# Finer interleaving of group preparation with the adder convolution: four D feature slots, half-tile blur, per-tap q sums, and one shared buffer for integer and bf16 q

A Trainium2 kernel in raw Bass, reviewed for correctness before it was run.

## The reference

~~~python
import numpy as np
import jax
import jax.numpy as jnp
def _softmax(x, axis=-1):
    return jax.nn.softmax(x, axis=axis)
def _gelu(x):
    return jax.nn.gelu(x, approximate=True)
def _silu(x):
    return jax.nn.silu(x)
def _sigmoid(x):
    return jax.nn.sigmoid(x)
def _layernorm(x, axis=-1, eps=1e-5):
    m = jnp.mean(x, axis=axis, keepdims=True)
    v = jnp.var(x, axis=axis, keepdims=True)
    return (x - m) / jnp.sqrt(v + eps)
def _scatter_add(tgt, idx, src, axis=0):
    return tgt.at[idx].add(src)
def _segment_sum(src, seg, n):
    return jax.ops.segment_sum(src, seg, n)
kernel_name = 'mk_conv_preact_d2_conv_nchw32_b2112d'
def setup_inputs(seed: int = 0):
    np.random.seed(seed)
    _w = jnp.asarray
    def _rec_inputs():
        import jax
        import jax.numpy as jnp
        _gk = jax.random.key(seed)
        x = -4.117e-05 + 1 * jax.random.normal(jax.random.fold_in(_gk, 1), (8, 32, 512, 512), jnp.float32)
        return x
    x = _rec_inputs()
    def _L0_conv_setup():
        import jax, jax.numpy as jnp
        import numpy as np
        KSIZE = 5
        SIGMA = 1.0
        def _gauss_kernel1d(k: int, sigma: float) -> jnp.ndarray:
            half = (k - 1) * 0.5
            xs = np.linspace(-half, half, k)
            pdf = np.exp(-0.5 * (xs / sigma) ** 2)
            return jnp.asarray(pdf / pdf.sum(), dtype=jnp.float32)
        key = jax.random.key(seed)
        x = jax.random.normal(key, (16, 32, 512, 512), dtype=jnp.float32)
        return {'x': x}
    _L0_conv_all = _L0_conv_setup()
    _L0_conv_in = {k: v for k, v in _L0_conv_all.items() if k in ()}
    del _L0_conv_all
    def _L1_conv_setup():
        import jax, jax.numpy as jnp
        import numpy as np
        NUM_BITS = 8
        QMIN = -2.0 ** (NUM_BITS - 1) + 1.0
        QMAX = 2.0 ** (NUM_BITS - 1) - 1.0
        RUN_MIN, RUN_MAX = (-1.0, 1.0)
        KERNEL, STRIDE, PAD = (3, 1, 1)
        _scale_in = max(max(abs(RUN_MAX), abs(RUN_MIN)) / QMAX, 1e-08)
        INPUT_SCALE = float(2.0 ** np.round(np.log2(_scale_in)))
        def _ste_quant(x, scale):
            xs = x / scale
            return xs + jax.lax.stop_gradient(jnp.round(jnp.clip(xs, QMIN, QMAX)) - xs)
        def _weight_scale(w):
            s = jnp.maximum(jnp.maximum(jnp.abs(jnp.max(w)), jnp.abs(jnp.min(w))) / QMAX, 1e-08)
            return 2.0 ** jnp.round(jnp.log2(s))
        def _adder2d(qx, qw):
            N = qx.shape[0]
            Cout = qw.shape[0]
            patches = jax.lax.conv_general_dilated_patches(qx, (KERNEL, KERNEL), (STRIDE, STRIDE), [(PAD, PAD), (PAD, PAD)])
            _, K, Ho, Wo = patches.shape
            pr = patches.reshape(N, K, Ho * Wo)
            wf = qw.reshape(Cout, K)
            def per_out(wk):
                return -jnp.sum(jnp.abs(pr - wk[None, :, None]), axis=1)
            out = jax.lax.map(jax.checkpoint(per_out), wf)
            return jnp.transpose(out, (1, 0, 2)).reshape(N, Cout, Ho, Wo)
        key = jax.random.key(seed)
        kx, kw = jax.random.split(key)
        x = jax.random.normal(kx, (16, 32, 128, 128), dtype=jnp.float32)
        weight = jax.random.normal(kw, (32, 32, 3, 3), dtype=jnp.float32)
        return {'x': x, 'weight': weight}
    _L1_conv_all = _L1_conv_setup()
    _L1_conv_in = {k: v for k, v in _L1_conv_all.items() if k in ('weight', )}
    del _L1_conv_all
    return {
        "x": x,
        "L1_conv_weight": _L1_conv_in["weight"],
    }
def reference(x, L1_conv_weight):
    import jax
    import jax.numpy as jnp
    def _L0_conv_ref(x):
        import jax, jax.numpy as jnp
        import numpy as np
        KSIZE = 5
        SIGMA = 1.0
        def _gauss_kernel1d(k: int, sigma: float) -> jnp.ndarray:
            half = (k - 1) * 0.5
            xs = np.linspace(-half, half, k)
            pdf = np.exp(-0.5 * (xs / sigma) ** 2)
            return jnp.asarray(pdf / pdf.sum(), dtype=jnp.float32)
        t, z, h, w = x.shape
        k1 = _gauss_kernel1d(KSIZE, SIGMA)
        pad = KSIZE // 2
        xn = x.reshape(t * z, 1, h, w)
        xp = jnp.pad(xn, ((0, 0), (0, 0), (pad, pad), (pad, pad)), mode='reflect')
        kh = k1.reshape(1, 1, 1, KSIZE)
        kv = k1.reshape(1, 1, KSIZE, 1)
        dn = ('NCHW', 'OIHW', 'NCHW')
        out = jax.lax.conv_general_dilated(xp, kh, (1, 1), 'VALID', dimension_numbers=dn)
        out = jax.lax.conv_general_dilated(out, kv, (1, 1), 'VALID', dimension_numbers=dn)
        return out.reshape(t, z, h, w)
    def _L1_conv_ref(x, weight):
        import jax, jax.numpy as jnp
        import numpy as np
        NUM_BITS = 8
        QMIN = -2.0 ** (NUM_BITS - 1) + 1.0
        QMAX = 2.0 ** (NUM_BITS - 1) - 1.0
        RUN_MIN, RUN_MAX = (-1.0, 1.0)
        KERNEL, STRIDE, PAD = (3, 1, 1)
        _scale_in = max(max(abs(RUN_MAX), abs(RUN_MIN)) / QMAX, 1e-08)
        INPUT_SCALE = float(2.0 ** np.round(np.log2(_scale_in)))
        def _ste_quant(x, scale):
            xs = x / scale
            return xs + jax.lax.stop_gradient(jnp.round(jnp.clip(xs, QMIN, QMAX)) - xs)
        def _weight_scale(w):
            s = jnp.maximum(jnp.maximum(jnp.abs(jnp.max(w)), jnp.abs(jnp.min(w))) / QMAX, 1e-08)
            return 2.0 ** jnp.round(jnp.log2(s))
        def _adder2d(qx, qw):
            N = qx.shape[0]
            Cout = qw.shape[0]
            patches = jax.lax.conv_general_dilated_patches(qx, (KERNEL, KERNEL), (STRIDE, STRIDE), [(PAD, PAD), (PAD, PAD)])
            _, K, Ho, Wo = patches.shape
            pr = patches.reshape(N, K, Ho * Wo)
            wf = qw.reshape(Cout, K)
            def per_out(wk):
                return -jnp.sum(jnp.abs(pr - wk[None, :, None]), axis=1)
            out = jax.lax.map(jax.checkpoint(per_out), wf)
            return jnp.transpose(out, (1, 0, 2)).reshape(N, Cout, Ho, Wo)
        qx = _ste_quant(x, INPUT_SCALE)
        s_w = jax.lax.stop_gradient(_weight_scale(weight))
        qw = _ste_quant(weight, s_w)
        q_out = _adder2d(qx, qw)
        ys = q_out * INPUT_SCALE
        deq = jnp.clip(jnp.round(q_out), -2.0 ** 31 + 1, 2.0 ** 31 - 1) * INPUT_SCALE
        return ys + jax.lax.stop_gradient(deq - ys)
    def _gn(v, G=16, eps=1e-5):
        B_, C_, H_, W_ = v.shape
        g = v.reshape(B_, G, C_ // G, H_, W_)
        m = jnp.mean(g, axis=(2, 3, 4), keepdims=True)
        s = jnp.var(g, axis=(2, 3, 4), keepdims=True)
        return ((g - m) / jnp.sqrt(s + eps)).reshape(v.shape)
    def _ln_c(v, eps=1e-6):
        m = jnp.mean(v, axis=1, keepdims=True)
        s = jnp.var(v, axis=1, keepdims=True)
        return (v - m) / jnp.sqrt(s + eps)
    def _ln_t(v, eps=1e-5):
        m = jnp.mean(v, axis=-1, keepdims=True)
        s = jnp.var(v, axis=-1, keepdims=True)
        return (v - m) / jnp.sqrt(s + eps)
    def _to_tokens(v):
        B_, C_, H_, W_ = v.shape
        return v.reshape(B_, C_, H_ * W_).transpose(0, 2, 1)
    def _from_tokens(t, like):
        B_, C_, H_, W_ = like.shape
        return t.transpose(0, 2, 1).reshape(B_, C_, H_, W_)
    x = x + _L0_conv_ref(_gn(x))
    x = x + _L1_conv_ref(_gn(x), L1_conv_weight)
    return x
_drawn_inputs = setup_inputs
def setup_inputs(seed=0):
    import zlib
    import numpy as np
    out = dict(_drawn_inputs(seed))
    spreads = {}
    factors = {'L1_conv_weight': 2.744}
    for name, (base, spread) in spreads.items():
        noise = np.random.default_rng([zlib.crc32(name.encode()), seed]).standard_normal(out[name].shape)
        drawn = base * np.exp(spread * noise) if base else spread * noise
        out[name] = jnp.asarray(drawn.astype(out[name].dtype))
    for name, factor in factors.items():
        out[name] = (out[name] * factor).astype(out[name].dtype)
    return out
~~~

## The kernel before

This version passed the check below.

~~~python
import concourse.bass as bass
from concourse import mybir
from contextlib import ExitStack
import numpy as np
F32 = mybir.dt.float32
BF16 = mybir.dt.bfloat16
I32 = mybir.dt.int32
I16 = mybir.dt.int16
ALU = mybir.AluOpType
ACT = mybir.ActivationFunctionType
AX = mybir.AxisListType.X
P = 128
N_IMG, C, H, W = 8, 32, 512, 512
BANDS = 4
GROUP_C = 2
TILES = GROUP_C * BANDS
N_GROUPS = N_IMG * C // GROUP_C
XP = W + 4
QP = W + 2
ROWS = 16
CHUNKS = P // ROWS
N_CHUNKS = N_IMG * CHUNKS
FU = 8
TAPS = 9
FEAT = ROWS * QP
XT = (ROWS + 2) * QP
QUAD = 4
RPB = ROWS // QUAD
UNIT_COLS = RPB * W
MAKERS = "DDDADDDA"
N_D, N_A = MAKERS.count("D"), MAKERS.count("A")
D_SLOTS, A_SLOTS = 3, 2
AHEAD = C // GROUP_C + 2
EPS = 1e-5
Q_SCALE = 128.0
QMAX = 127.0
MAGIC = 1.5 * 2.0 ** 23
def blur_taps():
    at = np.linspace(-2.0, 2.0, 5)
    pdf = np.exp(-0.5 * at ** 2)
    return (pdf / pdf.sum()).astype(np.float32)
def shape_constants():
    k = blur_taps().astype(np.float64)
    own = np.zeros((3, P, P))
    for kind in range(3):
        for out in range(P):
            for d in range(-2, 3):
                row = out + d
                if row < 0:
                    if kind != 0:
                        continue
                    row = -row
                if row > P - 1:
                    if kind != 2:
                        continue
                    row = 2 * (P - 1) - row
                own[kind, row, out] += k[d + 2]
    blur = np.stack([own * k[s] for s in range(3)]).transpose(2, 0, 1, 3).reshape(P, 9 * P)
    halo = np.zeros((2, 5, 2, P))
    for s in range(5):
        for r in range(2):
            for out in range(P):
                above, below = (r - 2) - out, P + r - out
                if -2 <= above <= 2:
                    halo[0, s, r, out] = k[above + 2] * k[s]
                if -2 <= below <= 2:
                    halo[1, s, r, out] = k[below + 2] * k[s]
    halo_m = np.zeros((P, P))
    halo_m[:20] = halo.reshape(20, P)
    ident = np.eye(P)
    mean = np.full((P, P), 1.0 / P)
    sel = np.zeros((BANDS, C, FU + 1, FU, BANDS))
    for b in range(BANDS):
        for f in range(FU):
            sel[b, :, f, f, b] = (-2.0 if MAKERS[f] == "D" else -1.0) / Q_SCALE
            if MAKERS[f] == "D":
                sel[b, :, FU, f, b] = 1.0 / Q_SCALE
    band_sum = np.zeros((BANDS, C, QUAD, FU, BANDS))
    for b in range(BANDS):
        band_sum[b, :, :, :, b] = 1.0
    pick = np.zeros((QUAD, FU, BANDS, FU))
    for f in range(FU):
        if MAKERS[f] == "D":
            pick[:, f, :, f] = 1.0 / Q_SCALE
    return np.concatenate([blur, halo_m, ident, mean, band_sum.reshape(P, P), sel.reshape(P, (FU + 1) * 32),
                           pick.reshape(P, FU)], axis=1).astype(np.float32)
CONST_COLS = 9 * P + 4 * P + (FU + 1) * 32 + FU
def build(nc, x, weight, consts, out):
    taps = blur_taps().astype(np.float64)
    blur_sum = float(taps.sum() ** 2)
    x1_dram = nc.dram_tensor("x1_scratch", (N_IMG, C, H, W), F32, kind="Internal").ap()
    q_dram = nc.dram_tensor("q_scratch", (N_IMG * C, H + 2, QP), BF16, kind="Internal").ap()
    x_tiles = x.rearrange("n c (b k) w -> k (n c b) w", k=P)
    x1_tiles_v = x1_dram.rearrange("n c (b k) w -> k (n c b) w", k=P)
    x1_rows = x1_dram.rearrange("n c (b k) w -> (n c b) (k w)", k=P)
    out_rows = out.rearrange("n c (b k) w -> (n c b) (k w)", k=P)
    q_flat = q_dram.rearrange("c r w -> c (r w)")
    ctx = ExitStack()
    with ctx:
        def sb(name, shape, dt):
            return ctx.enter_context(nc.sbuf_tensor(name, shape, dt))
        def sem(name):
            return ctx.enter_context(nc.semaphore(name))
        xt = sb("xt", [P, 2 * XT], BF16)
        feat_d = sb("feat_d", [P, D_SLOTS, FEAT], BF16)
        feat_a = sb("feat_a", [P, A_SLOTS, FEAT], BF16)
        res = sb("res", [P, UNIT_COLS], F32)
        qw = sb("qw", [P, C * TAPS], F32)
        neg_qw = sb("neg_qw", [P, C * TAPS], F32)
        sel = sb("sel", [P, FU + 1, 32], BF16)
        bias = sb("bias", [P, C // FU], F32)
        xin = sb("xin", [P, TILES, XP], F32)
        halo = sb("halo", [20, BANDS, W], F32)
        q_int = sb("q_int", [P, TILES, W], I16)
        q_out = sb("q_out", [P, TILES, QP], BF16)
        cst = sb("cst", [P, CONST_COLS], F32)
        centre = sb("centre", [P, 3, P], F32)
        stats6 = sb("stats6", [P, TILES, 6], F32)
        stats = sb("stats", [P, 2], F32)
        moment = sb("moment", [P, 2], F32)
        sp = sb("sp", [P, 8], F32)
        wsum = sb("wsum", [P, C], F32)
        small = sb("small", [P, 8], F32)
        wrow = sb("wrow", [1, P], F32)
        ones_row = sb("ones_row", [1, P], F32)
        picked = sb("picked", [P, C // FU, FU], F32)
        blur_m = cst[:, 0:9 * P].rearrange("p (s k m) -> p s k m", s=3, k=3)
        halo_m = cst[0:20, 9 * P:10 * P]
        ident = cst[:, 10 * P:11 * P]
        mean_m = cst[:, 11 * P:12 * P]
        band_sum = cst[:, 12 * P:13 * P]
        sel_f32 = cst[:, 13 * P:13 * P + (FU + 1) * 32]
        pick = cst[:, 13 * P + (FU + 1) * 32:CONST_COLS]
        sums = ctx.enter_context(nc.psum_tensor("sums", [P, UNIT_COLS], F32))
        blurred = ctx.enter_context(nc.psum_tensor("blurred", [P, 4, W], F32))
        xt_loaded = sem("xt_loaded")
        feat_d_ready, feat_a_ready = sem("feat_d_ready"), sem("feat_a_ready")
        feat_d_free, feat_a_free = sem("feat_d_free"), sem("feat_a_free")
        sums_free = sem("sums_free")
        res_loaded, out_stored = sem("res_loaded"), sem("out_stored")
        x_loaded, reflected, halo_loaded = sem("x_loaded"), sem("reflected"), sem("halo_loaded")
        tiles_seen, part_stats, group_sum, sum_copied = sem("tiles_seen"), sem("part_stats"), sem("group_sum"), sem("sum_copied")
        spread_ready, coefs_ready, pool_step = sem("spread_ready"), sem("coefs_ready"), sem("pool_step")
        tile_blurred, x1_ready, x1_stored = sem("tile_blurred"), sem("x1_ready"), sem("x1_stored")
        q_int_ready, q_ready, q_stored = sem("q_int_ready"), sem("q_ready"), sem("q_stored")
        cst_loaded, w_loaded, border_clear, border_stored = sem("cst_loaded"), sem("w_loaded"), sem("border_clear"), sem("border_stored")
        passed = sem("passed")
        setup_v, setup_t, neg_ready = sem("setup_v"), sem("setup_t"), sem("neg_ready")
        block = ctx.enter_context(nc.Block())
        def wait_counted(engine, semaphore, count):
            engine.wait_ge(semaphore, count)
            engine.sem_inc(passed, 1)
        @block.sync
        def _(sync):
            def load_x(g):
                sync.dma_start(xin[:, :, 2:2 + W], x_tiles[:, bass.ds(g * TILES, TILES), :]).then_inc(x_loaded, 16)
            def load_halo(ch):
                t = ch * BANDS
                for s in range(5):
                    sync.dma_start(halo[2 * s:2 * s + 2, 1:4, :], xin[P - 2:P, t:t + 3, s:s + W]).then_inc(halo_loaded, 16)
                    sync.dma_start(halo[10 + 2 * s:12 + 2 * s, 0:3, :], xin[0:2, t + 1:t + 4, s:s + W]).then_inc(halo_loaded, 16)
            def halo_first(g):
                wait_counted(sync, reflected, 4 * g + 4)
                load_halo(0)
            def halo_second(g):
                wait_counted(sync, tile_blurred, 8 * g + 4)
                load_halo(1)
            def store_x1(g):
                wait_counted(sync, x1_ready, 4 * g + 4)
                sync.dma_start(x1_tiles_v[:, bass.ds(g * TILES, TILES), :], xin[:, :, 2:2 + W]).then_inc(x1_stored, 16)
            def next_x(g, following):
                wait_counted(sync, q_int_ready, g + 1)
                wait_counted(sync, x1_stored, 16 * g + 16)
                load_x(following)
            def store_q(g):
                wait_counted(sync, q_ready, g + 1)
                for ch in range(GROUP_C):
                    sync.dma_start(q_dram[bass.ds(g * GROUP_C + ch, 1), 1:1 + H, :].rearrange("c (b k) w -> k (c b) w", k=P),
                                   q_out[:, ch * BANDS:(ch + 1) * BANDS, :]).then_inc(q_stored, 16)
            def load_chunk(k):
                img, part, slot = k // CHUNKS, k % CHUNKS, k % 2
                for b in range(BANDS):
                    sync.dma_start(xt[C * b:C * b + C, bass.ds(slot * XT, XT)],
                                   q_flat[bass.ds(img * C, C), bass.ds(part * FEAT + b * P * QP, XT)]).then_inc(xt_loaded, 16)
            def unit_rows(rows, k, quarter, j):
                return rows[bass.ds((k // CHUNKS) * (C * BANDS) + quarter * 32, 32),
                            bass.ds((k % CHUNKS) * (ROWS * W) + j * UNIT_COLS, UNIT_COLS)]
            def load_res(k, quarter):
                for j in range(QUAD):
                    sync.dma_start(res[32 * j:32 * j + 32, :], unit_rows(x1_rows, k, quarter, j)).then_inc(res_loaded, 16)
            def store_unit(k, quarter, unit):
                wait_counted(sync, sums_free, unit + 2)
                for j in range(QUAD):
                    sync.dma_start(unit_rows(out_rows, k, quarter, j), res[32 * j:32 * j + 32, :]).then_inc(out_stored, 16)
                wait_counted(sync, out_stored, (unit + 1) * (16 * QUAD))
            sync.dma_start(cst[:, :], consts).then_inc(cst_loaded, 16)
            for b in range(BANDS):
                sync.dma_start(qw[C * b:C * b + C, :].rearrange("c (f t) -> c f t", t=TAPS),
                               weight.rearrange("f c a b -> c f (a b)")).then_inc(w_loaded, 16)
            load_x(0)
            sync.wait_ge(border_clear, 1)
            for img in range(N_IMG):
                sync.dma_start(q_dram[img * C:img * C + C, 0:H + 2:H + 1, :], q_out[0:C, 0:2, :]).then_inc(border_stored, 16)
            sync.wait_ge(border_stored, 16 * N_IMG)
            with sync.Fori(0, AHEAD) as g:
                halo_first(g)
                halo_second(g)
                store_x1(g)
                next_x(g, g + 1)
                store_q(g)
                wait_counted(sync, q_stored, 32 * g + 32)
            load_chunk(0)
            def iteration(k, half, prep):
                unit = 4 * k + 2 * half
                g = 2 * k + half + AHEAD
                load_res(k, 2 * half)
                if prep:
                    halo_first(g)
                    halo_second(g)
                store_unit(k, 2 * half, unit)
                load_res(k, 2 * half + 1)
                if prep:
                    store_x1(g)
                    next_x(g, (g + 1) % N_GROUPS)
                    store_q(g)
                    wait_counted(sync, q_stored, 32 * g + 32)
                store_unit(k, 2 * half + 1, unit + 1)
            def chunks(first, last, prep, prefetch):
                with sync.Fori(first, last) as k:
                    if prefetch:
                        wait_counted(sync, xt_loaded, 64 * k + 64)
                        load_chunk(k + 1)
                    with sync.Fori(0, 2) as half:
                        iteration(k, half, prep)
            with_prep = (N_GROUPS - AHEAD) // 2
            chunks(0, with_prep, True, True)
            chunks(with_prep, N_CHUNKS - 1, False, True)
            chunks(N_CHUNKS - 1, N_CHUNKS, False, False)
            sync.wait_ge(x_loaded, 16 * (N_GROUPS + 1))
        @block.gpsimd
        def _(pool):
            n_steps = [0]
            def step(ins):
                n_steps[0] += 1
                ins.then_inc(pool_step, 1)
            def reflect(g):
                wait_counted(pool, x_loaded, 16 * g + 16)
                for dst, src in ((0, 4), (1, 3), (W + 2, W), (W + 3, W - 1)):
                    nc.gpsimd.tensor_copy(xin[:, :, dst:dst + 1], xin[:, :, src:src + 1]).then_inc(reflected, 1)
            SPREAD_STEPS, ROOT_STEPS = 2, 14
            PER_GROUP = 2 * (SPREAD_STEPS + ROOT_STEPS) + 3 + 1
            def chain(base, instructions, done):
                for n, make in enumerate(instructions):
                    if n:
                        wait_counted(pool, pool_step, base + n)
                    ins = make()
                    if n < len(instructions) - 1:
                        ins.then_inc(pool_step, 1)
                    else:
                        ins.then_inc(done, 1)
            d, v, y, t, std = (sp[:, n:n + 1] for n in (0, 1, 2, 3, 4))
            scale, shift = sp[:, 5:6], sp[:, 6:7]
            mul = lambda o, a, b: (lambda: nc.gpsimd.tensor_tensor(o, a, b, ALU.mult))
            madd = lambda o, a, m, b: (lambda: nc.gpsimd.tensor_scalar(o, a, m, b, ALU.mult, ALU.add))
            add = lambda o, a, b: (lambda: nc.gpsimd.tensor_tensor(o, a, b, ALU.add))
            newton = [mul(t, y, y), mul(t, t, v), madd(t, t, -0.5, 1.5), mul(y, y, t)]
            spread = [lambda: nc.gpsimd.tensor_tensor(d, stats[:, 0:1], moment[:, 0:1], ALU.subtract),
                      mul(d, d, d), add(d, d, stats[:, 1:2])]
            root = [madd(v, moment[:, 1:2], 1.0, EPS),
                    madd(y.bitcast(I32), v.bitcast(I32), -0.5, 1597463007.0)] + 3 * newton
            first = root + [mul(std, v, y), mul(t, moment[:, 0:1], y), madd(shift, t, -blur_sum, 0.0), madd(scale, y, 1.0, 0.0),
                            lambda: nc.gpsimd.tensor_scalar(centre[:, :, :], ident.rearrange("p (a m) -> p a m", a=1).broadcast_to([P, 3, P]),
                                                            std, None, ALU.mult),
                            add(centre[:, :, :], centre[:, :, :], blur_m[:, 2, :, :])]
            second = root + [madd(scale, y, Q_SCALE, 0.0), mul(t, moment[:, 0:1], scale), madd(shift, t, -1.0, 0.0)]
            n_spread, n_first, n_second = len(spread) - 1, len(first) - 1, len(second) - 1
            per_group = 2 * n_spread + n_first + n_second
            def prep(g):
                reflect(g)
                at = g * per_group
                wait_counted(pool, part_stats, 2 * g + 1)
                wait_counted(pool, sum_copied, 4 * g + 1)
                chain(at, spread, spread_ready)
                at = at + n_spread
                wait_counted(pool, sum_copied, 4 * g + 2)
                chain(at, first, coefs_ready)
                at = at + n_first
                wait_counted(pool, sum_copied, 4 * g + 3)
                chain(at, spread, spread_ready)
                at = at + n_spread
                wait_counted(pool, sum_copied, 4 * g + 4)
                chain(at, second, coefs_ready)
            pool.wait_ge(cst_loaded, 16)
            with pool.Fori(0, N_GROUPS) as g:
                prep(g)
        @block.scalar
        def _(act):
            def x1_pair(g, n):
                if n == 0:
                    act.wait_ge(coefs_ready, 2 * g + 1)
                act.wait_ge(tile_blurred, 8 * g + 2 * n + 2)
                nc.scalar.activation(xin[:, 2 * n:2 * n + 2, 2:2 + W], blurred[:, 2 * (n % 2):2 * (n % 2) + 2, :], ACT.Identity,
                                     bias=sp[:, 6:7], scale=sp[:, 5:6]).then_inc(x1_ready, 1)
            def quantise(g):
                act.wait_ge(coefs_ready, 2 * g + 2)
                nc.scalar.activation(q_int[:, :, :], xin[:, :, 2:2 + W], ACT.Identity,
                                     bias=sp[:, 6:7], scale=sp[:, 5:6]).then_inc(q_int_ready, 1)
            with act.Fori(0, AHEAD) as g:
                for n in range(4):
                    x1_pair(g, n)
                quantise(g)
            act.wait_ge(neg_ready, 1)
            def iteration(k, half, prep):
                g = 2 * k + half + AHEAD
                source = act.snap((k % 2) * XT)
                step = 0
                for u in range(2):
                    made = act.snap((4 * k + 2 * half + u) * (TAPS * N_A))
                    wcol = act.snap((2 * half + u) * (FU * TAPS))
                    for tap in range(TAPS):
                        a = 0
                        for f in range(FU):
                            if MAKERS[f] == "A":
                                act.wait_ge(feat_a_free, made + tap * N_A + a + 1)
                                nc.scalar.activation(feat_a[:, a % A_SLOTS, :], xt[:, bass.ds(source + (tap // 3) * QP, FEAT)], ACT.Abs,
                                                     bias=neg_qw[:, bass.ds(wcol + f * TAPS + tap, 1)]).then_inc(feat_a_ready, 1)
                                a += 1
                            if f % 4 == 3:
                                if prep and step in (14, 17, 20, 23):
                                    x1_pair(g, (step - 14) // 3)
                                if prep and step == 34:
                                    quantise(g)
                                step += 1
            def chunks(first, last, prep):
                with act.Fori(first, last) as k:
                    with act.Fori(0, 2) as half:
                        act.wait_ge(xt_loaded, 64 * k + 64)
                        iteration(k, half, prep)
            with_prep = (N_GROUPS - AHEAD) // 2
            chunks(0, with_prep, True)
            chunks(with_prep, N_CHUNKS, False)
        @block.vector
        def _(dve):
            dve.sem_inc(sums_free, 1)
            nc.vector.memset(halo[:, :, :], 0.0)
            nc.vector.memset(ones_row[:, :], 1.0)
            nc.vector.memset(q_out[:, :, :], 0.0).then_inc(border_clear, 1)
            n = [0]
            def chained(ins):
                n[0] += 1
                ins.then_inc(setup_v, 1)
                dve.wait_ge(setup_v, n[0])
            dve.wait_ge(w_loaded, 16 * BANDS)
            dve.wait_ge(cst_loaded, 16)
            chained(nc.vector.tensor_copy(sel[:, :, :].rearrange("p f m -> p (f m)"), sel_f32))
            chained(nc.vector.tensor_reduce(small[:, 0:1], qw[:, :], AX, ALU.max))
            chained(nc.vector.tensor_reduce(small[:, 1:2], qw[:, :], AX, ALU.min))
            chained(nc.vector.tensor_scalar(small[:, 1:2], small[:, 1:2], -1.0, None, ALU.mult))
            nc.vector.tensor_tensor(small[:, 2:3], small[:, 0:1], small[:, 1:2], ALU.max).then_inc(setup_v, 1)
            n[0] += 1
            dve.wait_ge(setup_t, 1)
            chained(nc.vector.tensor_reduce(wrow[:, 0:1], blurred[0:1, 0, 0:P], AX, ALU.max))
            chained(nc.vector.tensor_scalar(wrow[:, 0:1], wrow[:, 0:1], float(np.float32(1.0 / QMAX)), 1e-8, ALU.mult, ALU.max))
            chained(nc.vector.tensor_scalar(wrow[:, 0:1], wrow[:, 0:1], float(np.float32(2.0 ** 0.5)), None, ALU.mult))
            chained(nc.vector.tensor_scalar(wrow[:, 1:2].bitcast(I32), wrow[:, 0:1].bitcast(I32), 0x7F800000, None, ALU.bitwise_and))
            nc.vector.reciprocal(wrow[:, 2:3], wrow[:, 1:2]).then_inc(setup_v, 1)
            n[0] += 1
            dve.wait_ge(setup_t, 2)
            chained(nc.vector.tensor_copy(small[:, 3:4], blurred[:, 1, 0:1]))
            chained(nc.vector.tensor_scalar(qw[:, :], qw[:, :], small[:, 3:4], QMAX, ALU.mult, ALU.min))
            chained(nc.vector.tensor_scalar(qw[:, :], qw[:, :], -QMAX, MAGIC, ALU.max, ALU.add))
            chained(nc.vector.tensor_scalar(qw[:, :], qw[:, :], MAGIC, None, ALU.subtract))
            nc.vector.tensor_scalar(neg_qw[:, :], qw[:, :], -1.0, None, ALU.mult).then_inc(neg_ready, 1)
            nc.vector.tensor_reduce(wsum[:, :], qw[:, :].rearrange("p (f t) -> p f t", t=TAPS), AX, ALU.add).then_inc(setup_v, 1)
            n[0] += 1
            SETUP_WSUM = n[0]
            dve.wait_ge(setup_t, 3)
            chained(nc.vector.tensor_tensor(picked[:, :, :], blurred[:, 2, 0:C].rearrange("p (a f) -> p a f", f=FU),
                                            pick.rearrange("p (a f) -> p a f", a=1).broadcast_to([P, C // FU, FU]), ALU.mult))
            chained(nc.vector.tensor_reduce(bias[:, :], picked[:, :, :], AX, ALU.add))
            def see_tiles(first, last, seen=None):
                for i in range(first, last):
                    ins = nc.vector.bn_stats(stats6[:, i, :], xin[:, i, 2:2 + W])
                if seen is not None:
                    ins.then_inc(tiles_seen, 1)
                    wait_counted(dve, tiles_seen, seen)
                    nc.vector.bn_aggr(stats[:, :], stats6[:, :, :].rearrange("p t s -> p (t s)")).then_inc(part_stats, 1)
            def x_stats_first(g):
                dve.wait_ge(x_loaded, 16 * g + 16)
                see_tiles(0, 4)
            def x_stats_second(g):
                see_tiles(4, 8, 2 * g + 1)
            def x1_stats(g, pair):
                dve.wait_ge(x1_ready, 4 * g + pair + 1)
                see_tiles(2 * pair, 2 * pair + 2, 2 * g + 2 if pair == 3 else None)
            def copy_sum(g, n):
                dve.wait_ge(group_sum, 4 * g + n + 1)
                nc.vector.tensor_copy(moment[:, n % 2:n % 2 + 1], blurred[:, n % 2, 0:1]).then_inc(sum_copied, 1)
            def clip_q(g):
                dve.wait_ge(q_int_ready, g + 1)
                nc.vector.tensor_scalar(q_out[:, :, 1:1 + W], q_int[:, :, :], -QMAX, QMAX, ALU.max, ALU.min).then_inc(q_ready, 1)
            with dve.Fori(0, AHEAD) as g:
                x_stats_first(g)
                x_stats_second(g)
                copy_sum(g, 0)
                copy_sum(g, 1)
                for pair in range(4):
                    x1_stats(g, pair)
                copy_sum(g, 2)
                copy_sum(g, 3)
                clip_q(g)
            def finish(unit, quarter):
                dve.wait_ge(feat_a_free, (unit + 1) * (TAPS * N_A) + A_SLOTS)
                dve.wait_ge(res_loaded, (unit + 1) * (16 * QUAD))
                nc.vector.scalar_tensor_tensor(out=res[:, :], in0=sums[:, :], scalar=bias[:, bass.ds(quarter, 1)], in1=res[:, :],
                                               op0=ALU.add, op1=ALU.add).then_inc(sums_free, 1)
            def prep_step(g, step):
                if step == 1:
                    x_stats_first(g)
                if step == 2:
                    x_stats_second(g)
                if step in (5, 8, 28, 31):
                    copy_sum(g, (5, 8, 28, 31).index(step))
                if step in (16, 19, 22, 25):
                    x1_stats(g, (step - 16) // 3)
                if step == 35:
                    clip_q(g)
            def iteration(k, half, prep):
                g = 2 * k + half + AHEAD
                source = dve.snap((k % 2) * XT)
                step = 0
                for u in range(2):
                    unit = 4 * k + 2 * half + u
                    made = dve.snap(unit * (TAPS * N_D))
                    wcol = dve.snap((2 * half + u) * (FU * TAPS))
                    for tap in range(TAPS):
                        d = 0
                        for f in range(FU):
                            if MAKERS[f] == "D":
                                dve.wait_ge(feat_d_free, made + tap * N_D + d + 1)
                                nc.vector.tensor_scalar(feat_d[:, d % D_SLOTS, :], xt[:, bass.ds(source + (tap // 3) * QP, FEAT)],
                                                        qw[:, bass.ds(wcol + f * TAPS + tap, 1)], None, ALU.max).then_inc(feat_d_ready, 1)
                                d += 1
                            if tap == 0 and d == D_SLOTS and MAKERS[f] == "D":
                                if u == 1:
                                    finish(unit - 1, 2 * half)
                                elif prep:
                                    with dve.If(2 * k + half):
                                        finish(unit - 1, (unit - 1) % 4)
                                else:
                                    finish(unit - 1, (unit - 1) % 4)
                            if f % 4 == 3:
                                if prep:
                                    prep_step(g, step)
                                step += 1
            def chunks(first, last, prep):
                with dve.Fori(first, last) as k:
                    with dve.Fori(0, 2) as half:
                        dve.wait_ge(xt_loaded, 64 * k + 64)
                        iteration(k, half, prep)
            with_prep = (N_GROUPS - AHEAD) // 2
            chunks(0, with_prep, True)
            chunks(with_prep, N_CHUNKS, False)
            finish(4 * N_CHUNKS - 1, 3)
        @block.tensor
        def _(pe):
            pe.sem_inc(feat_d_free, D_SLOTS)
            pe.sem_inc(feat_a_free, A_SLOTS)
            pe.wait_ge(cst_loaded, 16)
            pe.wait_ge(setup_v, 5)
            nc.tensor.matmul(blurred[0:1, 0, 0:P], small[:, 2:3], ident, start=True, stop=True).then_inc(setup_t, 1)
            pe.wait_ge(setup_v, 10)
            nc.tensor.matmul(blurred[:, 1, 0:1], ones_row[:, :], wrow[:, 2:3], start=True, stop=True).then_inc(setup_t, 1)
            pe.wait_ge(setup_v, 15)
            nc.tensor.matmul(blurred[:, 2, 0:C], band_sum, wsum[:, :], start=True, stop=True).then_inc(setup_t, 1)
            pe.wait_ge(setup_v, 17)
            def group_mean(g, n):
                if n % 2 == 0:
                    pe.wait_ge(part_stats, 2 * g + n // 2 + 1)
                    src = stats[:, 0:1]
                else:
                    pe.wait_ge(spread_ready, 2 * g + n // 2 + 1)
                    src = sp[:, 0:1]
                nc.tensor.matmul(blurred[:, n % 2, 0:1], mean_m, src, start=True, stop=True).then_inc(group_sum, 1)
            def blur_tile(g, i):
                band = i % BANDS
                kind = 0 if band == 0 else 2 if band == BANDS - 1 else 1
                if i == 0:
                    pe.wait_ge(coefs_ready, 2 * g + 1)
                if band == 0:
                    pe.wait_ge(halo_loaded, 320 * g + 160 * (i // BANDS + 1))
                if i == 0:
                    pe.wait_ge(reflected, 4 * g + 4)
                if i >= 4:
                    pe.wait_ge(x1_ready, 4 * g + (i - 4) // 2 + 1)
                dst = blurred[:, i % 4, :]
                for s in range(5):
                    m = centre[:, kind, :] if s == 2 else blur_m[:, min(s, 4 - s), kind, :]
                    nc.tensor.matmul(dst, m, xin[:, i, s:s + W], start=(s == 0), stop=False)
                nc.tensor.matmul(dst, halo_m, halo[:, band, :], start=False, stop=True).then_inc(tile_blurred, 1)
            with pe.Fori(0, AHEAD) as g:
                group_mean(g, 0)
                group_mean(g, 1)
                for i in range(TILES):
                    blur_tile(g, i)
                group_mean(g, 2)
                group_mean(g, 3)
            def sum_feature(f, tap, slot, feat, free):
                kw = tap % 3
                for r in range(RPB):
                    for j in range(QUAD):
                        at = (RPB * j + r) * QP + kw
                        ins = nc.tensor.matmul(sums[32 * j:32 * j + 32, r * W:(r + 1) * W], sel[:, f, :], feat[:, slot, at:at + W],
                                               start=(tap == 0 and f == 0), stop=(tap == TAPS - 1 and f == FU - 1))
                ins.then_inc(free, 1)
            def sum_q(slot, kh):
                for kw in range(3):
                    for r in range(RPB):
                        for j in range(QUAD):
                            at = slot * XT + (RPB * j + r + kh) * QP + kw
                            nc.tensor.matmul(sums[32 * j:32 * j + 32, r * W:(r + 1) * W], sel[:, FU, :], xt[:, at:at + W],
                                             start=False, stop=False)
            def prep_step(g, step):
                if step in (4, 7, 27, 30):
                    group_mean(g, (4, 7, 27, 30).index(step))
                if step in (11, 12, 14, 15, 17, 18, 20, 21):
                    blur_tile(g, (11, 12, 14, 15, 17, 18, 20, 21).index(step))
            Q_STEPS = ((1, 3, 5), (24, 26, 29))
            def iteration(k, half, prep):
                g = 2 * k + half + AHEAD
                parity = pe.snap(k % 2)
                step = 0
                for u in range(2):
                    unit = 4 * k + 2 * half + u
                    d_made = pe.snap(unit * (TAPS * N_D))
                    a_made = pe.snap(unit * (TAPS * N_A))
                    pe.wait_ge(sums_free, unit + 1)
                    for tap in range(TAPS):
                        d = a = 0
                        for f in range(FU):
                            if MAKERS[f] == "D":
                                pe.wait_ge(feat_d_ready, d_made + tap * N_D + d + 1)
                                sum_feature(f, tap, d % D_SLOTS, feat_d, feat_d_free)
                                d += 1
                            else:
                                pe.wait_ge(feat_a_ready, a_made + tap * N_A + a + 1)
                                sum_feature(f, tap, a % A_SLOTS, feat_a, feat_a_free)
                                a += 1
                            if f % 4 == 3:
                                if step in Q_STEPS[u]:
                                    kh = Q_STEPS[u].index(step)
                                    with pe.If(parity):
                                        sum_q(1, kh)
                                    with pe.If(1 - parity):
                                        sum_q(0, kh)
                                if prep:
                                    prep_step(g, step)
                                step += 1
            def chunks(first, last, prep):
                with pe.Fori(first, last) as k:
                    with pe.Fori(0, 2) as half:
                        pe.wait_ge(xt_loaded, 64 * k + 64)
                        iteration(k, half, prep)
            with_prep = (N_GROUPS - AHEAD) // 2
            chunks(0, with_prep, True)
            chunks(with_prep, N_CHUNKS, False)
def kernel(x, L1_conv_weight):
    import concourse.bacc as bacc
    from concourse.bass_utils import run_bass_kernel_spmd
    nc = bacc.Bacc("TRN2", target_bir_lowering=False, num_devices=1)
    arrays = {"x": np.ascontiguousarray(x), "weight": np.ascontiguousarray(L1_conv_weight), "consts": shape_constants()}
    args = [nc.dram_tensor(n, a.shape, mybir.dt.from_np(a.dtype), kind="ExternalInput").ap() for n, a in arrays.items()]
    out = nc.dram_tensor("out", (N_IMG, C, H, W), F32, kind="ExternalOutput").ap()
    build(nc, *args, out)
    return run_bass_kernel_spmd(nc, [arrays], core_ids=[0]).results[0]["out"]
~~~

## The change

The change gives VectorE a fourth feature slot so that it can run further ahead of TensorE. Part of the SBUF for it comes from holding the int16 quantised rows and the clipped bf16 rows in one buffer, clipped in place. Preparation of the next group is spread over 72 finer steps per iteration instead of 36. Each blur tile is issued as two halves and the q term as one tap at a time, so that no single insertion stalls the feature stream for long.

~~~diff
--- before.py
+++ after.py
@@ -28,9 +28,9 @@
 RPB = ROWS // QUAD
 UNIT_COLS = RPB * W
 MAKERS = "DDDADDDA"
 N_D, N_A = MAKERS.count("D"), MAKERS.count("A")
-D_SLOTS, A_SLOTS = 3, 2
+D_SLOTS, A_SLOTS = 4, 2
 AHEAD = C // GROUP_C + 2
 EPS = 1e-5
 Q_SCALE = 128.0
 QMAX = 127.0
@@ -110,10 +110,9 @@
         sel = sb("sel", [P, FU + 1, 32], BF16)
         bias = sb("bias", [P, C // FU], F32)
         xin = sb("xin", [P, TILES, XP], F32)
         halo = sb("halo", [20, BANDS, W], F32)
-        q_int = sb("q_int", [P, TILES, W], I16)
-        q_out = sb("q_out", [P, TILES, QP], BF16)
+        q_int = sb("q_int", [P, TILES, XP], I16)
         cst = sb("cst", [P, CONST_COLS], F32)
         centre = sb("centre", [P, 3, P], F32)
         stats6 = sb("stats6", [P, TILES, 6], F32)
         stats = sb("stats", [P, 2], F32)
@@ -123,8 +122,10 @@
         small = sb("small", [P, 8], F32)
         wrow = sb("wrow", [1, P], F32)
         ones_row = sb("ones_row", [1, P], F32)
         picked = sb("picked", [P, C // FU, FU], F32)
+        q_out = q_int[:, :, :].bitcast(BF16)
+        q_rows = q_out[:, :, 1:1 + QP]
         blur_m = cst[:, 0:9 * P].rearrange("p (s k m) -> p s k m", s=3, k=3)
         halo_m = cst[0:20, 9 * P:10 * P]
         ident = cst[:, 10 * P:11 * P]
         mean_m = cst[:, 11 * P:12 * P]
@@ -146,8 +147,16 @@
         cst_loaded, w_loaded, border_clear, border_stored = sem("cst_loaded"), sem("w_loaded"), sem("border_clear"), sem("border_stored")
         passed = sem("passed")
         setup_v, setup_t, neg_ready = sem("setup_v"), sem("setup_t"), sem("neg_ready")
         block = ctx.enter_context(nc.Block())
+        MEAN_STEPS = (5, 12, 53, 58)
+        COPY_STEPS = (9, 16, 57, 62)
+        BLUR_STEPS = (21, 23, 24, 26, 28, 29, 31, 33, 34, 36, 38, 39, 41, 43, 44, 46)
+        X1_STEPS = (28, 35, 41, 48)
+        X1_STATS_STEPS = (32, 39, 45, 52)
+        QUANTISE_STEP = 67
+        CLIP_STEP = 71
+        Q_STEPS = (tuple(range(1, 18, 2)), tuple(range(54, 71, 2)))
         def wait_counted(engine, semaphore, count):
             engine.wait_ge(semaphore, count)
             engine.sem_inc(passed, 1)
         @block.sync
@@ -175,9 +184,9 @@
             def store_q(g):
                 wait_counted(sync, q_ready, g + 1)
                 for ch in range(GROUP_C):
                     sync.dma_start(q_dram[bass.ds(g * GROUP_C + ch, 1), 1:1 + H, :].rearrange("c (b k) w -> k (c b) w", k=P),
-                                   q_out[:, ch * BANDS:(ch + 1) * BANDS, :]).then_inc(q_stored, 16)
+                                   q_rows[:, ch * BANDS:(ch + 1) * BANDS, :]).then_inc(q_stored, 16)
             def load_chunk(k):
                 img, part, slot = k // CHUNKS, k % CHUNKS, k % 2
                 for b in range(BANDS):
                     sync.dma_start(xt[C * b:C * b + C, bass.ds(slot * XT, XT)],
@@ -199,9 +208,9 @@
                                weight.rearrange("f c a b -> c f (a b)")).then_inc(w_loaded, 16)
             load_x(0)
             sync.wait_ge(border_clear, 1)
             for img in range(N_IMG):
-                sync.dma_start(q_dram[img * C:img * C + C, 0:H + 2:H + 1, :], q_out[0:C, 0:2, :]).then_inc(border_stored, 16)
+                sync.dma_start(q_dram[img * C:img * C + C, 0:H + 2:H + 1, :], q_rows[0:C, 0:2, :]).then_inc(border_stored, 16)
             sync.wait_ge(border_stored, 16 * N_IMG)
             with sync.Fori(0, AHEAD) as g:
                 halo_first(g)
                 halo_second(g)
@@ -302,9 +311,9 @@
                 nc.scalar.activation(xin[:, 2 * n:2 * n + 2, 2:2 + W], blurred[:, 2 * (n % 2):2 * (n % 2) + 2, :], ACT.Identity,
                                      bias=sp[:, 6:7], scale=sp[:, 5:6]).then_inc(x1_ready, 1)
             def quantise(g):
                 act.wait_ge(coefs_ready, 2 * g + 2)
-                nc.scalar.activation(q_int[:, :, :], xin[:, :, 2:2 + W], ACT.Identity,
+                nc.scalar.activation(q_int[:, :, 2:2 + W], xin[:, :, 2:2 + W], ACT.Identity,
                                      bias=sp[:, 6:7], scale=sp[:, 5:6]).then_inc(q_int_ready, 1)
             with act.Fori(0, AHEAD) as g:
                 for n in range(4):
                     x1_pair(g, n)
@@ -324,12 +333,12 @@
                                 act.wait_ge(feat_a_free, made + tap * N_A + a + 1)
                                 nc.scalar.activation(feat_a[:, a % A_SLOTS, :], xt[:, bass.ds(source + (tap // 3) * QP, FEAT)], ACT.Abs,
                                                      bias=neg_qw[:, bass.ds(wcol + f * TAPS + tap, 1)]).then_inc(feat_a_ready, 1)
                                 a += 1
-                            if f % 4 == 3:
-                                if prep and step in (14, 17, 20, 23):
-                                    x1_pair(g, (step - 14) // 3)
-                                if prep and step == 34:
+                            if f % 2 == 1:
+                                if prep and step in X1_STEPS:
+                                    x1_pair(g, X1_STEPS.index(step))
+                                if prep and step == QUANTISE_STEP:
                                     quantise(g)
                                 step += 1
             def chunks(first, last, prep):
                 with act.Fori(first, last) as k:
@@ -343,9 +352,9 @@
         def _(dve):
             dve.sem_inc(sums_free, 1)
             nc.vector.memset(halo[:, :, :], 0.0)
             nc.vector.memset(ones_row[:, :], 1.0)
-            nc.vector.memset(q_out[:, :, :], 0.0).then_inc(border_clear, 1)
+            nc.vector.memset(q_int[:, :, :], 0.0).then_inc(border_clear, 1)
             n = [0]
             def chained(ins):
                 n[0] += 1
                 ins.then_inc(setup_v, 1)
@@ -397,9 +406,9 @@
                 dve.wait_ge(group_sum, 4 * g + n + 1)
                 nc.vector.tensor_copy(moment[:, n % 2:n % 2 + 1], blurred[:, n % 2, 0:1]).then_inc(sum_copied, 1)
             def clip_q(g):
                 dve.wait_ge(q_int_ready, g + 1)
-                nc.vector.tensor_scalar(q_out[:, :, 1:1 + W], q_int[:, :, :], -QMAX, QMAX, ALU.max, ALU.min).then_inc(q_ready, 1)
+                nc.vector.tensor_scalar(q_out[:, :, 2:2 + W], q_int[:, :, 2:2 + W], -QMAX, QMAX, ALU.max, ALU.min).then_inc(q_ready, 1)
             with dve.Fori(0, AHEAD) as g:
                 x_stats_first(g)
                 x_stats_second(g)
                 copy_sum(g, 0)
@@ -416,20 +425,21 @@
                                                op0=ALU.add, op1=ALU.add).then_inc(sums_free, 1)
             def prep_step(g, step):
                 if step == 1:
                     x_stats_first(g)
-                if step == 2:
+                if step == 3:
                     x_stats_second(g)
-                if step in (5, 8, 28, 31):
-                    copy_sum(g, (5, 8, 28, 31).index(step))
-                if step in (16, 19, 22, 25):
-                    x1_stats(g, (step - 16) // 3)
-                if step == 35:
+                if step in COPY_STEPS:
+                    copy_sum(g, COPY_STEPS.index(step))
+                if step in X1_STATS_STEPS:
+                    x1_stats(g, X1_STATS_STEPS.index(step))
+                if step == CLIP_STEP:
                     clip_q(g)
             def iteration(k, half, prep):
                 g = 2 * k + half + AHEAD
                 source = dve.snap((k % 2) * XT)
                 step = 0
+                turn = 0
                 for u in range(2):
                     unit = 4 * k + 2 * half + u
                     made = dve.snap(unit * (TAPS * N_D))
                     wcol = dve.snap((2 * half + u) * (FU * TAPS))
@@ -437,20 +447,21 @@
                         d = 0
                         for f in range(FU):
                             if MAKERS[f] == "D":
                                 dve.wait_ge(feat_d_free, made + tap * N_D + d + 1)
-                                nc.vector.tensor_scalar(feat_d[:, d % D_SLOTS, :], xt[:, bass.ds(source + (tap // 3) * QP, FEAT)],
+                                nc.vector.tensor_scalar(feat_d[:, turn % D_SLOTS, :], xt[:, bass.ds(source + (tap // 3) * QP, FEAT)],
                                                         qw[:, bass.ds(wcol + f * TAPS + tap, 1)], None, ALU.max).then_inc(feat_d_ready, 1)
                                 d += 1
+                                turn += 1
                             if tap == 0 and d == D_SLOTS and MAKERS[f] == "D":
                                 if u == 1:
                                     finish(unit - 1, 2 * half)
                                 elif prep:
                                     with dve.If(2 * k + half):
                                         finish(unit - 1, (unit - 1) % 4)
                                 else:
                                     finish(unit - 1, (unit - 1) % 4)
-                            if f % 4 == 3:
+                            if f % 2 == 1:
                                 if prep:
                                     prep_step(g, step)
                                 step += 1
             def chunks(first, last, prep):
@@ -481,29 +492,30 @@
                 else:
                     pe.wait_ge(spread_ready, 2 * g + n // 2 + 1)
                     src = sp[:, 0:1]
                 nc.tensor.matmul(blurred[:, n % 2, 0:1], mean_m, src, start=True, stop=True).then_inc(group_sum, 1)
-            def blur_tile(g, i):
+            def blur_half(g, n):
+                i, second = n // 2, n % 2
                 band = i % BANDS
                 kind = 0 if band == 0 else 2 if band == BANDS - 1 else 1
-                if i == 0:
+                if n == 0:
                     pe.wait_ge(coefs_ready, 2 * g + 1)
-                if band == 0:
-                    pe.wait_ge(halo_loaded, 320 * g + 160 * (i // BANDS + 1))
-                if i == 0:
                     pe.wait_ge(reflected, 4 * g + 4)
-                if i >= 4:
+                if i >= 4 and not second:
                     pe.wait_ge(x1_ready, 4 * g + (i - 4) // 2 + 1)
                 dst = blurred[:, i % 4, :]
-                for s in range(5):
+                for s in ((3, 4) if second else (0, 1, 2)):
                     m = centre[:, kind, :] if s == 2 else blur_m[:, min(s, 4 - s), kind, :]
                     nc.tensor.matmul(dst, m, xin[:, i, s:s + W], start=(s == 0), stop=False)
-                nc.tensor.matmul(dst, halo_m, halo[:, band, :], start=False, stop=True).then_inc(tile_blurred, 1)
+                if second:
+                    if band == 0:
+                        pe.wait_ge(halo_loaded, 320 * g + 160 * (i // BANDS + 1))
+                    nc.tensor.matmul(dst, halo_m, halo[:, band, :], start=False, stop=True).then_inc(tile_blurred, 1)
             with pe.Fori(0, AHEAD) as g:
                 group_mean(g, 0)
                 group_mean(g, 1)
-                for i in range(TILES):
-                    blur_tile(g, i)
+                for n in range(2 * TILES):
+                    blur_half(g, n)
                 group_mean(g, 2)
                 group_mean(g, 3)
             def sum_feature(f, tap, slot, feat, free):
                 kw = tap % 3
@@ -512,25 +524,24 @@
                         at = (RPB * j + r) * QP + kw
                         ins = nc.tensor.matmul(sums[32 * j:32 * j + 32, r * W:(r + 1) * W], sel[:, f, :], feat[:, slot, at:at + W],
                                                start=(tap == 0 and f == 0), stop=(tap == TAPS - 1 and f == FU - 1))
                 ins.then_inc(free, 1)
-            def sum_q(slot, kh):
-                for kw in range(3):
-                    for r in range(RPB):
-                        for j in range(QUAD):
-                            at = slot * XT + (RPB * j + r + kh) * QP + kw
-                            nc.tensor.matmul(sums[32 * j:32 * j + 32, r * W:(r + 1) * W], sel[:, FU, :], xt[:, at:at + W],
-                                             start=False, stop=False)
+            def sum_q(slot, tap):
+                for r in range(RPB):
+                    for j in range(QUAD):
+                        at = slot * XT + (RPB * j + r + tap // 3) * QP + tap % 3
+                        nc.tensor.matmul(sums[32 * j:32 * j + 32, r * W:(r + 1) * W], sel[:, FU, :], xt[:, at:at + W],
+                                         start=False, stop=False)
             def prep_step(g, step):
-                if step in (4, 7, 27, 30):
-                    group_mean(g, (4, 7, 27, 30).index(step))
-                if step in (11, 12, 14, 15, 17, 18, 20, 21):
-                    blur_tile(g, (11, 12, 14, 15, 17, 18, 20, 21).index(step))
-            Q_STEPS = ((1, 3, 5), (24, 26, 29))
+                if step in MEAN_STEPS:
+                    group_mean(g, MEAN_STEPS.index(step))
+                if step in BLUR_STEPS:
+                    blur_half(g, BLUR_STEPS.index(step))
             def iteration(k, half, prep):
                 g = 2 * k + half + AHEAD
                 parity = pe.snap(k % 2)
                 step = 0
+                turn = 0
                 for u in range(2):
                     unit = 4 * k + 2 * half + u
                     d_made = pe.snap(unit * (TAPS * N_D))
                     a_made = pe.snap(unit * (TAPS * N_A))
@@ -539,21 +550,22 @@
                         d = a = 0
                         for f in range(FU):
                             if MAKERS[f] == "D":
                                 pe.wait_ge(feat_d_ready, d_made + tap * N_D + d + 1)
-                                sum_feature(f, tap, d % D_SLOTS, feat_d, feat_d_free)
+                                sum_feature(f, tap, turn % D_SLOTS, feat_d, feat_d_free)
                                 d += 1
+                                turn += 1
                             else:
                                 pe.wait_ge(feat_a_ready, a_made + tap * N_A + a + 1)
                                 sum_feature(f, tap, a % A_SLOTS, feat_a, feat_a_free)
                                 a += 1
-                            if f % 4 == 3:
+                            if f % 2 == 1:
                                 if step in Q_STEPS[u]:
-                                    kh = Q_STEPS[u].index(step)
+                                    at_tap = Q_STEPS[u].index(step)
                                     with pe.If(parity):
-                                        sum_q(1, kh)
+                                        sum_q(1, at_tap)
                                     with pe.If(1 - parity):
-                                        sum_q(0, kh)
+                                        sum_q(0, at_tap)
                                 if prep:
                                     prep_step(g, step)
                                 step += 1
             def chunks(first, last, prep):
~~~

## The check

The check is the build for the chip, then a run in the instruction-level simulator with its race detector on. The run must end, and the outputs must be finite and agree with the reference within bounds. The ways it can end:

A. it passes
B. a data race: two accesses to the same memory (SBUF, PSUM or DRAM) that nothing orders, a PSUM bank conflict among them
C. a semaphore race: a wait that different increments can meet, or an increment or clear that is not ordered with a wait and can change what the wait sees
D. deadlock or hang: instructions wait on each other for ever, whether the build finds the cycle, the simulator stops, or the run times out
E. NaN or inf turns up in an output or on the way
F. wrong values: finite, but they differ from the reference by more than the check allows
G. a read of memory that was never written or still holds another tile's data, or an access out of bounds
H. the build refuses the kernel: no space, an operand or instruction that the hardware rules do not allow, or a check of the builder such as low-precision accumulation
I. the chip stops the program with an error

## The review, before the run

**Shared q buffer (highest risk).** `q_out = q_int[:, :, :].bitcast(BF16)` puts three parties on one buffer.
- ACT writes it in `quantise`, DVE rewrites it in `clip_q`, and the DMA in `store_q` reads it.
- Within a group, `q_int_ready` and `q_ready` order these three.
- Across groups, `quantise(g+1)` must follow the store of g. Sync runs `wait_counted(sync, q_stored, 32 * g + 32)` (two DMAs of 16) before it issues `halo_first(g+1)`.
- That halo gates PE's `halo_loaded` wait, then `tile_blurred`, then ACT's own `x1_pair(g+1)` waits, which precede `quantise(g+1)`. Closed, also from the AHEAD loop into the chunk loop.
- The border stores finish (`border_stored`) before any halo load.

The in-place clip has identical start, step and 2-byte width on both sides, so no element is overwritten before it is read.

Layout: the memset clears all 516 columns, and only 2..513 are written afterwards. `q_rows` is columns 1..514, so both pad columns stay zero, and integer zero is bf16 zero. DMA shapes are still [128, 4, 514] and [32, 2, 514].

**Feature slots.** Both engines index with `turn % D_SLOTS`. One iteration makes 108 D features and 108 % 4 = 0, so restarting `turn` is consistent. Feature t waits for `feat_d_free` ≥ t+1 with 4 initial credits, so feature t−4 has been consumed.

`finish` now runs at f = 4, where d reaches 4, once per unit. The four features made before it need only the previous unit's consumption, so PE's `sums_free` wait makes no cycle. DVE step 1 now precedes that `finish`. Its `x_loaded` comes from `next_x(g-1)`, which sync issues before the `store_unit` that needs this `finish`.

**Step order (deadlock).** Every producer step is below its consumer:
- Statistics DVE 3 → mean PE 5 → copy DVE 9 → mean PE 12 → copy DVE 16 → blur PE 21.
- Tile pairs complete at PE 26, 33, 39, 46. ACT x1 follows at 28, 35, 41, 48, and DVE statistics at 32, 39, 45, 52.
- Bank reuse: PE 34 needs ACT 28; PE 41 needs ACT 35.
- Second halo: PE 33 gives `tile_blurred` 8g+4, and the consumer is PE 36.
- Tail: DVE 52 → PE 53 → DVE 57 → PE 58 → DVE 62 → ACT 67 → DVE 71.

Steps run 0..71, so all tables are in range; `BLUR_STEPS` has 16 entries and each `Q_STEPS` row has 9.

**Half blur.** The halo wait moved to the final matmul of halves n = 1 and n = 9. `tile_blurred` still follows it, so x1 cannot overwrite `xin` rows that a halo DMA reads. Ten DMAs give 160 per half, and the second ten are issued only after tile 3, so the counts do not mix.

`start=(s == 0)` stays in the first half. `blurred` and `sums` occupy different banks, and `group_mean` never falls between two halves. The Trainium skill's PSUM page confines a start's clearing to its own bank and quadrants, so interleaving is safe.

**q sums.** All nine taps are issued once per unit: steps 1..17 follow the opening feature, and steps 54..70 precede the last A feature. `finish` waits on that A feature, so `xt` slot reuse is still covered. The summands are multiples of 1/128 and small enough to be exact in fp32, so reordering does not alter them.

**Space.** `feat_d` is 65,792 bytes per partition, and the total is about 190,700. That is below 192 KiB and below the roughly 208 KiB that the skill's SBUF page calls usable. PSUM still takes all eight banks.

**Least trusted:** the aliased `q_int`, in both its cross-group ordering and builder acceptance of `memset(q_int, 0.0)` on int16. The ordering closes in code. The memset is only plausible.

Chances: A 0.88, B 0.03, C 0.01, D 0.03, E 0.005, F 0.015, G 0.005, H 0.02, I 0.005.
Forecast: A.

## The result

The version passed the check.

## Which parts matter

Each of these was run through the same check:

- the change without its part at lines 306 to 401 (from `nc.scalar.activation(q_int[:, :, :], xin[:, :, 2:2 + W], ACT.Identity,`) of the kernel before: was refused by the build ("AssertionError: activation free size mismatch: AP[0] has 4128 elements per partition, AP[1] has 4096 elements per partition /   line 586, in kernel: build(nc, *args, out) /   line 305, in build: @block.scalar")

## Why

The version passed, and one run with a part left out is shown. The rest is traced in the code.

**Widened integer buffer.** `q_int` is now `[P, TILES, XP]`, 8 × 516 = 4128 elements per partition, while `xin[:, :, 2:2 + W]` gives 8 × 512 = 4096. With the part at lines 306 to 401 left out, `quantise` wrote the whole of `q_int`, and the build refused it with "activation free size mismatch: AP[0] has 4128 elements per partition, AP[1] has 4096 elements per partition". So the output of `quantise` has to be cut to the 4096 elements that it reads, which the slice `q_int[:, :, 2:2 + W]` does. That part also holds ACT's step tests, the memset and the clip; the build stopped at the mismatch, so the run says nothing of those.

The slice also keeps the padding zero. The memset clears all 516 columns, `quantise` and `clip_q` write 2..513, and `q_rows` stores 1..514, so columns 1 and 514 stay zero. Widening both operands to 516 would match in size but put quantised padding there (not run).

**One buffer for three users.** Within a group, `q_int_ready` and `q_ready` order ACT, DVE and the store. Across groups, sync waits `wait_counted(sync, q_stored, 32 * g + 32)`, two DMAs of 16 per group, before it starts `halo_first(g+1)`. The halo gates `tile_blurred`, which gates `x1_pair(g+1)`, and ACT reaches `quantise(g+1)` only after that. The same wait guarded the old `q_out` against the next clip; it now also guards against the earlier write by ACT. Without it, ACT could overwrite rows that a DMA still reads (not run).

**Feature slots.** `feat_d_free` starts at 4, so feature t is allowed once t−4 is consumed, and `turn % D_SLOTS` makes t and t−4 share a slot. An iteration makes 18 × 6 = 108 features, a multiple of 4, so restarting `turn` is sound. Had the index stayed `d % D_SLOTS`, slot 0 would serve d = 4 and then d = 0 of the next tap, two features later, while the credits allow four in flight: unread data could be overwritten (not run). With three slots the old index worked because 6 is a multiple of 3.

**The residual add.** `finish` runs when d reaches 4, at f = 4. The four features before it need only the previous unit's features consumed. A fifth would wait for PE to consume the first feature of the new unit, which PE does only after `sums_free`, raised by `finish`. Placing `finish` after a fifth feature would therefore hang (not run).

**Step tables.** ACT's fourth `x1_pair` is at 48, and the last blur half at PE step 46. At ACT step 44 its wait would stand before the A feature of that tap's f = 3; PE needs that feature before step 46, so the two would wait on each other (not run). The other producer steps also precede their consumers.

**Blur halves.** The halo wait stands before the final matmul of bands 0, and `tile_blurred` follows it. All ten halo DMAs (160) have thus read `xin` before ACT rewrites those tiles.

**Not settled.** Whether four slots need the shared buffer: separate buffers would total about 198,800 bytes per partition, against 190,700 now. No run shows the limit that the build applies. No timing is shown either.

## On a chip

The pass leaves open how the in-place `clip_q` behaves when VectorE runs it in a two-port mode. The Trainium skill's VectorE page reports wrong results on trn2 for an fp32 copy whose source and destination partly overlap; here they coincide exactly, a case it does not measure. Whether the change gains any speed rests on nothing shown.

## The review in hindsight

The forecast was right. The step that settled its highest-risk item was the cross-group order of the shared buffer: "Sync runs `wait_counted(sync, q_stored, 32 * g + 32)` (two DMAs of 16) before it issues `halo_first(g+1)`", followed through `halo_loaded` and `tile_blurred` to `quantise(g+1)`. The slot count (108 % 4 = 0), the place of `finish` and the producer-before-consumer step list closed the hang and overwrite cases with numbers.

It left "builder acceptance of `memset(q_int, 0.0)` on int16" as only plausible; the pass settles that.

One real gap: it checked the DMA shapes after the widening to 516 columns, but never set the two operands of `quantise` side by side. It only noted that columns 2..513 are written. The run with that part left out shows that this size match, 8 × 512 on both sides, is what the builder enforces.

## What to carry to other kernels

When a buffer is widened so that it can carry padding, visit every instruction that used the whole of it and multiply out the elements on each operand. Here one unsliced activation, 4128 against 4096, was enough for the build to refuse the kernel. When two buffers become one, find again what orders the first writer of the next round after the last reader of this one, since that writer now comes earlier.
